# A change to a kernel

A Trainium2 kernel in raw Bass. Each change is traced through the code before it is run; then its result is given, and at the end why.

## The inputs

From the reference program:

~~~python
kernel_name = 'mk_macaron_d1_jaxref_r8_72c62c'
~~~

The reference program's inputs, by name, type and shape:

~~~text
L0_attn_x: float32 [4, 512, 256]
L0_attn_wq_codes: float32 [256, 2048]
L0_attn_wq_scales: float32 [8, 2048]
L0_attn_bq: float32 [2048]
L0_attn_wk_codes: float32 [256, 2048]
L0_attn_wk_scales: float32 [8, 2048]
L0_attn_bk: float32 [2048]
L0_attn_wv_codes: float32 [256, 2048]
L0_attn_wv_scales: float32 [8, 2048]
L0_attn_bv: float32 [2048]
L0_attn_wo_codes: float32 [2048, 256]
L0_attn_wo_scales: float32 [64, 256]
L0_attn_bo: float32 [256]
L0_ffn_router_w: float32 [16, 256]
L0_ffn_gate_w: float32 [16, 256, 128]
L0_ffn_up_w: float32 [16, 256, 128]
L0_ffn_down_w: float32 [16, 128, 256]
L0_ffn_shared_gate_w: float32 [256, 256]
L0_ffn_shared_up_w: float32 [256, 256]
L0_ffn_shared_down_w: float32 [256, 256]
~~~

## The kernel

This version passes the check below. Parts that the changes do not touch are left out, as marked.

~~~python
from contextlib import ExitStack
import concourse.bass as bass
from concourse import mybir
P = 128
F32 = mybir.dt.float32
F32R = mybir.dt.float32r
BF16 = mybir.dt.bfloat16
I32 = mybir.dt.int32
U32 = mybir.dt.uint32
ALU = mybir.AluOpType
ACT = mybir.ActivationFunctionType
AX_X = mybir.AxisListType.X
SP_ENGINE = mybir.EngineType.SP
PE_ENGINE = mybir.EngineType.PE
B, S, D = 4, 512, 256
NTOK = B * S
NT = NTOK // P
KT = D // P
H, HD = 16, 128
QB = S // P
NE, TOPK, FE, FS = 16, 2, 128, 256
HG = 4
NG = H // HG
UNITS = B * H
LN_EPS = 1e-5
ROOT_SEED = float(0x5F3759DF)
SM_SCALE = float(HD) ** -0.5
REGION = NTOK + P
SPARE = NE * REGION
XROWS = SPARE + P
ROW = D + 1
FILL = P * NE // P
NR = 48
NPAIR = NR // 2
W_SH = KT * 2 * FS + (FS // P) * D
W_EX = KT * 2 * FE + D
CH = W_EX
SH_CHUNKS = W_SH // CH
NCHUNK = SH_CHUNKS + NE
STAGES = 3
RESULTS = 3
EARLY = (1, 2)
FIRST_PRE = 3
SECOND_PRE = 9
PART = 2 * HD
PARTS_G = 4 * HG
C_ID, C_IOTA, C_J, C_S = 0, 128, 144, 176
C_LE = C_S + 2 * NE + 1
C_T = C_LE + NE * NE
C_FILL = C_T + 2
C_ROW = C_FILL + 2
C_N = C_ROW + NPAIR + NR // 6
GROUPS = (1, 3) + 5 * (4,)
FIRST_RUN = 4
assert ((QB - 1) * S * TOPK - NE * (P - 1)) / P > 2 * FIRST_RUN - 1
O_XT = 0
O_SH = O_XT + 2 * KT * NTOK
O_Z = O_SH + 2 * W_SH
O_SMALL = O_Z + NE * 2 * W_EX
R_WORDS = O_SMALL + 3072
Y_WORDS = NT * ROW
O_PM = Y_WORDS
O_RAW = O_PM + QB * S
WORK = O_RAW + STAGES * CH
def wait(eng, sem, value):
    if value > 0:
        eng.wait_ge(sem, value)
class Carver:
    def __init__(self, tensor, start=0):
        self.t, self.at = tensor, start
    def cut(self, words):
        a = self.t[:, self.at:self.at + words]
        self.at += words
        return a
class Steps:
    def __init__(self, eng, sem):
        self.eng, self.sem, self.n = eng, sem, 0
    def did(self, ins):
        ins.then_inc(self.sem, 1)
        self.n += 1
    def settle(self):
        self.eng.wait_ge(self.sem, self.n)
    def link(self, ins):
        self.did(ins)
        self.settle()
class Views:
    pass
SEMAPHORES = (
    "cst_in rw_in rw tri b_in bo_in bo bias w_hi w_lo e_in dv av pool_steps "
    "pre_in pre_mul pre_out "
    "rstd0 rstda rstd1 ve0 vea ve1 lnact xn_act0 xn_acta xn_act1 xn_dve0 xn_dvea xn_dve1 xn_pool1 "
    "xt0 xta xt1 xt_hi0 xt_hia xt_hi1 xt_lo0 xt_loa xt_lo1 "
    "lg0 lg1 lg_sb rk_sb l_read0 l_read1 hot0 hot1 e2 rank0 rank1 cnt pos0 pos1 posp meta xn2 "
    "tt row behind fill0 gpos empty scat0 scat_a scat_b scat_2 scat_3 toff0 toff1 weighted comb1p "
    "gu silu h h_hi h_lo dn x_add "
    "r_xt r_xhi r_xlo r_gu r_silu r_h r_ht "
    "r_hhi r_hlo r_dn r_ev comb0 comb1 out "
    "wprep q k v s t o y q_hi q_lo k_hi k_lo v_hi v_lo max exp rsum norm norm_act t_hi t_lo o_hi o_lo y_add"
# ... lines 99 to 232 left out
def shared_banks(f, step):
    return (6, 0) if f == 0 and step < EARLY[0] else (0, 6)
def shared_place(m, f, k):
    if k < 2 * EARLY[f]:
# ... lines 237 to 246 left out
START.update({u: ("V", u + 3) for u in range(13, UNITS - 3)})
# ... lines 248 to 258 left out
def sync_program(nc, sp, t, m, s):
# ... lines 260 to 290 left out
    def tile_loads(f):
# ... lines 292 to 300 left out
        for group in GROUPS:
# ... lines 302 to 308 left out
            for p, word in enumerate(words, done):
                places = ((word & 511) * P, (word >> 9) * P)
# ... lines 311 to 344 left out
    sp.wait_ge(s["comb0"], B)
# ... lines 346 to 358 left out
    def expert(e):
        sp.dma_start(m.We[:, e].bitcast(F32).rearrange("p l n -> p (l n)"), m.w_dram[e]).then_inc(s["e_in"], 16)
# ... lines 361 to 365 left out
    sp.wait_ge(s["o"], UNITS - 4)
    for e in (2, 3, 4):
        expert(e)
    for hh in range(HG - 1):
        sp.wait_ge(s["k"], UNITS - 3 + hh)
        sp.wait_ge(s["q"], UNITS - 3 + hh)
        sp.wait_ge(s["y"], UNITS - 3 + hh)
        expert(8 + hh)
    sp.wait_ge(s["s"], 4 * UNITS)
    sp.wait_ge(s["o"], UNITS)
    for e in (5, 6, 7, 12, 13, 14, 15):
        expert(e)
    sp.wait_ge(s["y"], UNITS)
# ... lines 379 to 394 left out
def pool_program(nc, pool, m, s):
# ... lines 396 to 439 left out
    def gather(b):
        wait(pool, s["comb0"], b)
# ... lines 442 to 455 left out
        if q == QB - 1:
            pool.wait_ge(s["behind"], 1)
            pool.wait_ge(s["xt_hi0"], KT * QB)
            nc.gpsimd.indirect_dma_start(
                out=m.xs_words, out_offset=bass.IndirectOffsetOnAxis(ap=m.fill[:, 0:1], axis=0),
                in_=m.any_rows, in_offset=None).then_inc(s["fill0"], 16)
        to_experts(0, q, 1, rows_of(q), sent, D)
    st = Steps(pool, s["pool_steps"])
    pool.wait_ge(s["b_in"], 16)
    nc.gpsimd.tensor_scalar(m.bias[:, 0, :], m.bias[:, 0, :], SM_SCALE, None, ALU.mult).then_inc(s["bias"], 1)
    values = [("v", i) for i in range(HG)]
    others = [(a, i) for i in range(HG) for a in "qko"]
    def part_of(g, kind, hh):
        return g * PARTS_G + (hh if kind == "v" else HG + 3 * hh + "qko".index(kind))
    def scaled(g, kind, hh):
        n = part_of(g, kind, hh)
        pool.wait_ge(m.raw_in[n % 4], 16 * (n // 4 + 1))
        codes, scales = m.raw[:, 0, n % 4, :], m.raw[:, 1, n % 4, :]
        if kind == "q":
            st.link(nc.gpsimd.tensor_scalar(scales, scales, SM_SCALE, None, ALU.mult))
        st.link(nc.gpsimd.tensor_tensor(codes, codes, scales, ALU.mult))
    def halved(g, kind, hh):
        codes = m.raw[:, 0, part_of(g, kind, hh) % 4, :]
        if kind == "v":
            wait(pool, s["v"], 16 * g - 16)
            hi, lo = (m.Wv[:, g % 2, l, :, hh * HD:(hh + 1) * HD] for l in range(2))
            src = codes.rearrange("p (k n) -> p k n", k=KT)
        else:
            hi, lo = (m.Wh[:, hh, "qko".index(kind), l, :] for l in range(2))
            src = codes
            if g > 0:
                pool.wait_ge(s["y" if kind == "o" else kind], 16 * g - 3 + hh)
        st.link(nc.gpsimd.tensor_copy(hi, src))
        nc.gpsimd.tensor_tensor(lo, src, hi.bitcast(F32), ALU.subtract).then_inc(s["wprep"], 1)
    def weights(g, kinds):
        for kind, hh in kinds:
            scaled(g, kind, hh)
            halved(g, kind, hh)
    def presplit(e):
        pool.wait_ge(s["pre_in"], 16 * (e + 1))
        wait(pool, s["pre_out"], 16 * e)
        src = m.pre_raw[:, e % 2, :]
        hi, lo = (m.pre_w[:, l, :].bitcast(F32R) for l in range(2))
        nc.gpsimd.tensor_copy(hi, src).then_inc(s["pre_mul"], 1)
        pool.wait_ge(s["pre_mul"], 2 * e + 1)
        nc.gpsimd.tensor_tensor(lo, src, m.pre_w[:, 0, :], ALU.subtract).then_inc(s["pre_mul"], 1)
    for kind, hh in values:
        scaled(0, kind, hh)
    pool.wait_ge(s["r_dn"], NPAIR)
    for kind, hh in values[:3]:
        halved(0, kind, hh)
    for sem in m.put:
        pool.wait_ge(sem, 16 * (NPAIR // RESULTS))
    pool.wait_ge(s["gpos"], 2 * TOPK)
    gather(0)
    halved(0, *values[3])
    weights(0, others[:2])
    gather(1)
    weights(0, others[2:])
    gather(2)
    weights(1, values)
    gather(3)
    for e in range(FIRST_PRE):
        presplit(e)
    weights(1, others)
    pool.wait_ge(s["bo_in"], 16)
    pool.wait_ge(s["y_add"], B)
    for b in range(B):
        xb = m.X[:, QB * b:QB * b + QB, :]
        nc.gpsimd.tensor_tensor(xb, xb, m.bo.unsqueeze(1).broadcast_to([P, QB, D]), ALU.add).then_inc(s["bo"], 1)
    for e in range(FIRST_PRE, SECOND_PRE):
        presplit(e)
    weights(2, values + others)
    for e in range(SECOND_PRE, NE):
        presplit(e)
    weights(3, values + others)
    pool.wait_ge(s["pre_out"], 16 * NE)
    pool.wait_ge(s["bo"], B)
    def normalize(q):
        pool.wait_ge(s["rstd1"], q + 1)
        for i in range(QB * q, QB * q + QB):
            nc.gpsimd.tensor_scalar(m.rows[:, i, 0:D], m.X[:, i, :], m.mv[:, i, 0:1], m.rstd[:, 0, i:i + 1],
                                    ALU.subtract, ALU.mult).then_inc(s["xn_pool1"], 1)
        pool.wait_ge(s["xn_pool1"], QB * (q + 1))
    rank = m.rk_sb.rearrange("p (t e) -> p t e", e=NE).unsqueeze(1).broadcast_to([P, TOPK, QB, NE])
    def positions(q):
        g, hot = nc.gpsimd, m.hot[:, q % 2]
        pool.wait_ge(s["rk_sb"], q + 1)
        st.link(g.tensor_tensor(hot, hot, rank, ALU.mult))
        for n in (8, 4, 2, 1):
            st.link(g.tensor_tensor(hot[:, :, :, 0:n], hot[:, :, :, 0:n], hot[:, :, :, n:2 * n], ALU.add))
        g.tensor_copy(m.pos[:, :, QB * q:QB * q + QB], hot[:, :, :, 0]).then_inc(s["posp"], 1)
    normalize(0)
    normalize(1)
    positions(0)
    pool.wait_ge(s["empty"], 16 * (NE + 2))
    scatter(0)
    normalize(2)
    st.link(nc.gpsimd.tensor_copy(m.rows_2[:, 0:QB, 0:D], m.rows[:, 2 * QB:3 * QB, 0:D]))
    positions(1)
    scatter(1)
    scatter(2)
    scatter(3)
    results()
    pool.wait_ge(s["x_add"], 2 * QB + 4)
    xb = m.X[:, QB:2 * QB, :]
    for k in range(TOPK):
        pool.wait_ge(s["weighted"], k + 1)
        ins = nc.gpsimd.tensor_tensor(xb, xb, m.yw[:, k], ALU.add)
        if k == 0:
# ... lines 566 to 568 left out
def act_program(nc, act, m, s):
# ... lines 570 to 594 left out
    split = iter(range(NCHUNK))
# ... lines 596 to 599 left out
    def shared(f, k):
        act.wait_ge(s["gu"], 2 * QB * f + k + 1)
        wait(act, s["h_lo"], 2 * QB * f + k - 1)
        nc.scalar.activation(shared_place(m, f, k), halves(bank[4 + k % 2][:]), ACT.Silu).then_inc(s["silu"], 1)
    def shared_hi(f, k):
        act.wait_ge(s["h"], 2 * QB * f + k + 1)
        wait(act, s["dn"], 2 * QB * f + 2 * (k // 2))
        nc.scalar.activation(halves(m.hT[:, k % 2, 0, :]), shared_place(m, f, k), ACT.Copy).then_inc(s["h_hi"], 1)
# ... lines 608 to 658 left out
    shared(0, 0)
    split_hi(1)
    shared_hi(0, 0)
    xt_his(0, 3, 0)
    split_hi(3)
    shared(0, 1)
    split_hi(2)
    shared_hi(0, 1)
# ... lines 667 to 672 left out
    for k in range(2 * EARLY[0], last[0]):
        shared(0, k)
        shared_hi(0, k)
    for k in last:
        shared(0, k)
# ... lines 678 to 680 left out
    for k in last:
        shared_hi(0, k)
# ... lines 683 to 705 left out
    def extra(event):
# ... lines 707 to 709 left out
        elif kind in ("Ta", "T1"):
            xt_hi(kind[1], *at, 0)
        elif kind == "L1":
# ... lines 713 to 724 left out
        exp_(u, 1)
        norm(u, 0)
        norm(u, 1)
        behind()
        exp_(u, 2)
        exp_(u, 3)
    act.wait_ge(s["bias"], 1)
    qk_hi(1, m.kT, "k", 0, 1)
    qk_hi(0, m.qT, "q", 0, 0)
    v_hi(0, 4)
    exp_(0, 0)
    exp_(0, 1)
    norm(0, 0)
    v_hi(1, 5)
    norm(0, 1)
    exp_(0, 2)
    exp_(0, 3)
    v_hi(2, 6)
    v_hi(3, 7)
    for u in range(UNITS):
        more = u + 1 < UNITS
        if u in START:
            extra(START[u])
        elif more:
            qk_hi(0, m.qT, "q", u + 1, 0)
        t_hi(u, 0)
        t_hi(u, 1)
        if more:
            qk_hi(1, m.kT, "k", u + 1, 1)
            if u in START:
                qk_hi(0, m.qT, "q", u + 1, 0)
        if u in MID:
            extra(MID[u])
        t_hi(u, 2)
        t_hi(u, 3)
        if u in RSTD and RSTD[u][0] == "a":
            b = RSTD[u][1]
            normalize("a", b, xna(b), range(QB))
        if more:
            softmax(u + 1, lambda: behind(u))
        else:
            behind(u)
        if u in STATS:
            rstd(*STATS[u])
        act.wait_ge(s["o"], u + 1)
        wait(act, s["y"], u)
        h = HG * group_of(u) + u % HG
        nc.scalar.activation(m.oT[:, 0, :], bank[1][:], ACT.Identity, bias=m.bias[:, 2, h:h + 1],
                             scale=1.0).then_inc(s["o_hi"], 1)
        if u in STATS_END:
            rstd(*STATS_END[u])
    rstd("1", 3)
    normalize("1", 3, rows_of(3), (2, 3))
    xt_his("1", 3, 2)
    second_rows(3, m.rows_2[:, QB:2 * QB, :])
    choice_weights(1)
    for k in range(2 * EARLY[1]):
        shared(1, k)
        shared_hi(1, k)
    tiles(1)
    for k in range(2 * EARLY[1], 2 * QB):
        shared(1, k)
        shared_hi(1, k)
    act.wait_ge(m.y_last[1], 16 + 32)
    for k in range(TOPK):
        for i in range(QB):
            ins = nc.scalar.activation(m.yw[:, k, i, :], m.yx[:, 1, k, i, :], ACT.Copy, scale=m.wt[:, k, QB + i:QB + i + 1])
        ins.then_inc(s["weighted"], 1)
def dve_program(nc, dve, m, s):
    X, bank = m.X, m.bank
    v_ = nc.vector
    st = Steps(dve, s["dv"])
    te3 = lambda a: a.rearrange("p (t e) -> p t e", e=NE)
    def block_statistics(q, i):
        st.did(v_.bn_stats(m.stats[:, i, :], X[:, QB * q + i, :]))
    def statistics(ph, q):
        for i in range(QB):
            block_statistics(q, i)
        all_blocks(q)
    def all_blocks(q):
        st.settle()
        for i in range(QB):
            st.did(v_.bn_aggr(m.mv[:, QB * q + i, :], m.stats[:, i, :]))
        st.settle()
    def variance(ph, q):
        v_.tensor_scalar(m.ln[:, q % 2, 0, :], m.mv[:, QB * q:QB * q + QB, 1], LN_EPS, None, ALU.add)\
            .then_inc(s[f"ve{ph}"], 1)
    lnact = [0]
    def rstd(ph, q):
        ve, r0, a, b = (m.ln[:, q % 2, i, :] for i in range(4))
        tiles = slice(QB * q, QB * q + QB)
        lnact[0] += 2
        dve.wait_ge(s["lnact"], lnact[0])
        dve.wait_ge(s[f"ve{ph}"], q + 1 - (ph == "a"))
        st.link(v_.scalar_tensor_tensor(out=a, in0=ve, scalar=-0.5, in1=r0, op0=ALU.mult, op1=ALU.mult))
        st.link(v_.tensor_tensor(b, a, r0, ALU.mult))
        st.link(v_.scalar_tensor_tensor(out=m.rstd[:, 0, tiles], in0=b, scalar=1.5, in1=r0, op0=ALU.add, op1=ALU.mult))
        v_.scalar_tensor_tensor(out=m.rstd[:, 1, tiles], in0=m.mv[:, tiles, 0], scalar=-1.0,
                                in1=m.rstd[:, 0, tiles], op0=ALU.mult, op1=ALU.mult).then_inc(s[f"rstd{ph}"], 1)
    def root(ph, q):
        ve, r0, a, b = (m.ln[:, q % 2, i, :] for i in range(4))
        tiles = slice(QB * q, QB * q + QB)
        st.link(v_.tensor_scalar(ve, m.mv[:, tiles, 1], LN_EPS, None, ALU.add))
        st.link(v_.tensor_scalar(a.bitcast(I32), ve.bitcast(I32), 1, None, ALU.logical_shift_right))
        st.link(v_.tensor_scalar(r0.bitcast(I32), a.bitcast(I32), -1.0, ROOT_SEED, ALU.mult, ALU.add))
        for new in (r0, r0, m.rstd[:, 0, tiles]):
            st.link(v_.scalar_tensor_tensor(out=a, in0=ve, scalar=-0.5, in1=r0, op0=ALU.mult, op1=ALU.mult))
            st.link(v_.tensor_tensor(b, a, r0, ALU.mult))
            st.link(v_.scalar_tensor_tensor(out=new, in0=b, scalar=1.5, in1=r0, op0=ALU.add, op1=ALU.mult))
        v_.scalar_tensor_tensor(out=m.rstd[:, 1, tiles], in0=m.mv[:, tiles, 0], scalar=-1.0,
                                in1=m.rstd[:, 0, tiles], op0=ALU.mult, op1=ALU.mult).then_inc(s[f"rstd{ph}"], 1)
    def normalize(ph, q, dst, tiles):
        for i in tiles:
            n = QB * q + i
# ... lines 839 to 845 left out
    split = iter(range(NCHUNK))
# ... lines 847 to 946 left out
    def shared_h(f, k):
        shared_mul(f, k)
        shared_lo(f, k)
    def shared_mul(f, k):
        dve.wait_ge(s["silu"], 2 * QB * f + k + 1)
        sg = shared_place(m, f, k)
        v_.tensor_tensor(sg, halves(bank[shared_banks(f, k // 2)[0] + k % 2][:]), sg, ALU.mult).then_inc(s["h"], 1)
    def shared_lo(f, k):
        j, sg = k % 2, shared_place(m, f, k)
        dve.wait_ge(s["h_hi"], 2 * QB * f + k + 1)
        v_.tensor_tensor(halves(m.hT[:, j, 1, :]), sg, halves(m.hT[:, j, 0, :].bitcast(F32)), ALU.subtract)\
            .then_inc(s["h_lo"], 1)
    def shared_add(f, step):
        for i in range(2):
            dve.wait_ge(s["dn"], 2 * QB * f + 2 * step + i + 1)
            x2 = X[:, QB * step + 2 * i:QB * step + 2 * i + 2, :].rearrange("p t d -> p (t d)")
            v_.scalar_tensor_tensor(out=x2, in0=bank[shared_banks(f, step)[1] + i][:], scalar=0.5, in1=x2, op0=ALU.mult, op1=ALU.add)\
                .then_inc(s["x_add"], 1)
# ... lines 965 to 986 left out
    def combine_block(b, k, i):
        if i == 0:
            dve.wait_ge((m.y_first, m.y_in)[k][b], 16 * QB)
            if k == 0:
                dve.wait_ge(s["x_add"], 2 * (b + 1))
# ... lines 992 to 995 left out
        if k == 1 and i == QB - 1:
            ins.then_inc(s["comb0"], 1)
# ... lines 998 to 1002 left out
    def combined(b):
        dve.wait_ge(s["comb0"], b + 1)
# ... lines 1005 to 1021 left out
    variance("0", 1)
    dve.wait_ge(s["rw"], 1)
    v_.tensor_tensor(m.rw[:, :, 1, :], m.rwT[:], m.rw[:, :, 0, :].bitcast(F32), ALU.subtract).then_inc(s["rw"], 1)
    xt_los("0", 0, 0)
    rstd("0", 1)
    dve.wait_ge(s["cst_in"], 48)
    st.link(v_.tensor_copy(m.A[0:1, 0, :], m.cst[0:1, C_S:C_S + NE]))
    st.did(v_.tensor_copy(m.tri[:], m.tri_one[:, 0:P]))
    v_.tensor_copy(m.one[:], m.tri_one[:, P:2 * P]).then_inc(s["tri"], 1)
    st.did(v_.tensor_copy(m.begin, c1[:, C_S:C_S + 2 * NE + 1]))
    choose(0, 0, L0)
    dve.wait_ge(m.x_in[2], 16)
    statistics("0", 2)
    variance("0", 2)
    positions(0, 0, K0)
    xt_los("0", 1, 0)
    rstd("0", 2)
    split_lo(3)
    choose(0, 1, L0)
    dve.wait_ge(m.x_in[3], 16)
    statistics("0", 3)
    variance("0", 3)
    positions(0, 1, K0)
    xt_los("0", 2, 0)
    rstd("0", 3)
    split_lo(3)
    choose(0, 2, L0)
    shared_mul(0, 0)
    split_lo(1)
    shared_lo(0, 0)
    positions(0, 2, K0)
    xt_los("0", 3, 0)
    split_lo(3)
    choose(0, 3, L0)
    shared_mul(0, 1)
    split_lo(2)
    shared_lo(0, 1)
    positions(0, 3, K0)
    split_lo(2)
    counted(0, CNT)
    behind()
    tables(0)
    shared_add(0, 0)
    tables_row(0)
    split_lo(2)
    shifts()
    split_lo(NCHUNK)
    tiles(0)
    xna = lambda b: m.xna[:, b % 2]
    shared_h(0, 2)
    shared_h(0, 3)
    shared_mul(0, 4)
    combine_half(0, 0)
    shared_lo(0, 4)
    shared_add(0, 1)
    shared_h(0, 5)
    combine_half(0, 1)
    combined(0)
    statistics("a", 0)
    root("a", 0)
    dve.wait_ge(s["rstda"], 1)
    normalize("a", 0, xna(0), (0, 1))
    shared_mul(0, 6)
    shared_mul(0, 7)
    xt_los("a", 0, 2)
    shared_lo(0, 6)
    shared_lo(0, 7)
    def v_lo(n, bk=0):
        dve.wait_ge(s["v_hi"], n + 1)
        par = n // 4 % 2
        v_.tensor_tensor(m.V[:, par, 1, n % 4, :], bank[bk][:], m.V[:, par, 0, n % 4, :].bitcast(F32), ALU.subtract)\
            .then_inc(s["v_lo"], 1)
    def bias_lo(bk, dst, name, u, which):
        h = HG * group_of(u) + u % HG
        dve.wait_ge(s[f"{name}_hi"], u + 1)
        v_.scalar_tensor_tensor(out=dst[:, 1, :], in0=bank[bk][:], scalar=m.bias[:, which, h:h + 1],
                                in1=dst[:, 0, :].bitcast(F32), op0=ALU.add, op1=ALU.subtract)\
            .then_inc(s[f"{name}_lo"], 1)
    def max_(u, qb):
        dve.wait_ge(s["s"], 4 * u + (qb + 1))
        wait(dve, s["exp"], 4 * u + qb - 3)
        v_.reduce_max(m.mx[:, qb:qb + 1], bank[2 + qb % 2][:], AX_X, negate=True).then_inc(s["max"], 1)
    def rsum(u, qb):
        dve.wait_ge(s["exp"], 4 * u + (qb + 1))
        wait(dve, s["norm_act"], 2 * u)
        v_.reciprocal(m.ri[:, qb:qb + 1], m.sm[:, qb:qb + 1]).then_inc(s["rsum"], 1)
    def norm(u, qb):
        dve.wait_ge(s["rsum"], 4 * u + (qb + 1))
        v_.tensor_scalar(m.Pm[:, qb, :], m.Pm[:, qb, :], m.ri[:, qb:qb + 1], None, ALU.mult).then_inc(s["norm"], 1)
    def t_lo(u, kb):
        dve.wait_ge(s["t_hi"], 4 * u + (kb + 1))
        v_.tensor_tensor(m.PT[:, 1, kb, :], bank[4 + kb % 2][:], m.PT[:, 0, kb, :].bitcast(F32), ALU.subtract)\
            .then_inc(s["t_lo"], 1)
    def y_add(it):
        b = it % B
        dve.wait_ge(s["y"], 4 * it + 4)
        if B <= it < 2 * B:
            dve.wait_ge(s["bo"], b + 1)
        for i in range(2):
            x2 = X[:, QB * b + 2 * i:QB * b + 2 * i + 2, :].rearrange("p t d -> p (t d)")
            ins = v_.tensor_tensor(x2, bank[6 + i][:], x2, ALU.add)
            if i == 0:
                st.did(ins)
        ins.then_inc(s["y_add"], 1)
    def extra(event):
        kind, *at = event
        if kind == "V":
            v_lo(*at)
        elif kind in ("Ta", "T1"):
            xt_lo(kind[1], *at, 0)
    def block_taken(u, i):
        ph, q = STATS[u]
        if i == 0:
            if ph == "a":
                combined(q)
            else:
                dve.wait_ge(s["y_add"], 13 + q)
# ... lines 1139 to 1176 left out
    shared_add(0, 2)
# ... lines 1178 to 1182 left out
    rsum(0, 1)
    v_lo(1, 5)
    combine_block(1, 0, 1)
    max_(0, 2)
    max_(0, 3)
    shared_add(0, 3)
    for qb in range(2, QB):
        rsum(0, qb)
        norm(0, qb)
    combine_block(1, 0, 2)
    combine_block(1, 0, 3)
    v_lo(2, 6)
    v_lo(3, 7)
    for u in range(UNITS):
        more = u + 1 < UNITS
        if u in START:
            extra(START[u])
        elif more:
            bias_lo(0, m.qT, "q", u + 1, 0)
        t_lo(u, 0)
        t_lo(u, 1)
        if u in RSTD:
            rstd(*RSTD[u])
        if more:
            bias_lo(1, m.kT, "k", u + 1, 1)
            if u in START:
                bias_lo(0, m.qT, "q", u + 1, 0)
        if u >= 4 and u % 4 == 0:
            y_add(u // 4 - 1)
        if u in MID:
            extra(MID[u])
        if more:
            softmax(u + 1, lambda kb: t_lo(u, kb))
        else:
            t_lo(u, 2)
            t_lo(u, 3)
            choose(1, 2, lg4(bank[3][:, 0:2 * QB * NE]))
        bias_lo(1, m.oT, "o", u, 2)
        if u in STATS_END:
            ph, q = STATS_END[u]
            dve.wait_ge(s["y_add"], 13 + q)
            st.settle()
            statistics(ph, q)
            variance(ph, q)
    positions(1, 2, K0)
    y_add(UNITS // 4 - 1)
    dve.wait_ge(s["y_add"], UNITS // 4)
    st.settle()
    statistics("1", 3)
    variance("1", 3)
    rstd("1", 3)
    dve.wait_ge(s["rstd1"], QB)
    normalize("1", 3, m.rows[:, 3 * QB:4 * QB, :], (0, 1))
    xt_los("1", 3, 2)
    choose(1, 3, L0)
    positions(1, 3, K0)
    counted(1, CNT)
    tables(1)
    shared_h(1, 0)
    tables_row(1)
    shared_h(1, 1)
    choice_weights(1)
    shared_add(1, 0)
    for step in range(1, EARLY[1]):
        shared_h(1, 2 * step)
        shared_h(1, 2 * step + 1)
        shared_add(1, step)
    tiles(1)
    def combine(b):
        dve.wait_ge(m.y_last[b], 16 + 32)
        dve.wait_ge(s["x_add"], 2 * QB + 2 * (b + 1))
        for k in range(TOPK):
            for i in range(QB):
                n = QB * b + i
                ins = v_.scalar_tensor_tensor(out=X[:, n, :], in0=m.yx[:, b, k, i, :], scalar=m.wt[:, k, n:n + 1],
                                              in1=X[:, n, :], op0=ALU.mult, op1=ALU.add)
                if k == 1 and i % 2 == 1:
                    ins.then_inc(s["comb1"], 1)
                else:
                    st.did(ins)
            if k == 0:
                st.settle()
    late = iter(range(2 * EARLY[1], 2 * QB))
    for k in late:
        shared_h(1, k)
        if k == 2 * QB - 2:
            break
    combine(0)
    for step in range(EARLY[1], QB - 1):
        shared_add(1, step)
    for k in late:
        shared_h(1, k)
    shared_add(1, QB - 1)
    combine(2)
    combine(3)
def product(nc, out, pairs, first=True):
    n = len(pairs)
    for i, (ah, al, bh, bl) in enumerate(pairs):
        nc.tensor.matmul(out, ah, bh, start=(i == 0 and first), stop=False)
        nc.tensor.matmul(out, ah, bl, start=False, stop=False)
        last = nc.tensor.matmul(out, al, bh, start=False, stop=(i == n - 1))
    return last
def pe_program(nc, pe, m, s):
    bank, xT, ident = m.bank, m.xT, m.ident
    def transposed(ph, q, kt, bk, src):
        for i in range(QB):
            last = nc.tensor.transpose(bank[bk][:, i * P:(i + 1) * P], src[:, i, kt * P:(kt + 1) * P], ident)
        last.then_inc(s[f"xt{ph}"], 1)
    rows_of = lambda q: m.rows[:, QB * q:QB * q + QB, :]
    xna = lambda b: m.xna[:, b % 2]
    def logits(f, q, out):
        n = 2 * NE
        for kt in range(KT):
            pe.wait_ge(s[f"xt_lo{f}"], KT * q + kt + 1)
            both, hi = m.rw[:, kt].rearrange("p l e -> p (l e)"), m.rw[:, kt, 0, :]
            for i in range(QB):
                tok = slice(q * S + i * P, q * S + (i + 1) * P)
                if kt == 0:
                    nc.tensor.matmul(out[:, i * n:(i + 1) * n], xT[:, 0, kt, tok], both, start=i == 0, stop=False)
                nc.tensor.matmul(out[:, i * n:i * n + NE], xT[:, 1, kt, tok], hi, start=False, stop=False)
                if kt > 0:
                    last = nc.tensor.matmul(out[:, i * n:(i + 1) * n], xT[:, 0, kt, tok], both, start=False,
                                            stop=i == QB - 1)
        last.then_inc(s[f"lg{f}"], 1)
    def ranks(f, q, out):
        pe.wait_ge(s[f"hot{f}"], q + 1)
        flat = m.A[:].rearrange("p t e -> p (t e)")
        at = (1 + QB * q) * NE
        nc.tensor.matmul(out, m.tri[:], flat[:, at:at + 64], start=True, stop=False)
        for back in range(QB * q + QB, 1, -1):
            a = max(0, back - 1 - QB * q) * NE
            nc.tensor.matmul(out[:, a:64], m.one[:], flat[:, at - back * NE + a:at - back * NE + 64],
                             start=False, stop=False)
        nc.tensor.matmul(out, m.one[:], flat[:, at - NE:at - NE + 64], start=False, stop=True)\
            .then_inc(s[f"rank{f}"], 1)
    def counts(f, out):
        for r, end in enumerate((NT - QB, NT)):
            for i in range(end):
                last = nc.tensor.matmul(out[:, r * NE:(r + 1) * NE], m.one[:], m.A[:, i + 1, :], start=(i == 0),
                                        stop=(i == end - 1))
        last.then_inc(s["cnt"], 1)
    def tables_row(f):
        pe.wait_ge(s["tt"], f + 1)
        at, row = TABLE[0], m.cst[:, C_ROW:C_ROW + NPAIR + NR // 6]
        nc.tensor.matmul(bank[2][0:1, at:at + NPAIR], m.tt[:, 1:2], row[:, 0:NPAIR], start=True, stop=True)
        nc.tensor.matmul(bank[2][0:1, at + NPAIR:TABLE[1]], m.tt[:, 0:1], row[:, NPAIR:], start=True, stop=True)\
            .then_inc(s["row"], 1)
    Wg = [m.Wsh[:, l, 0:W_SH - 2 * D].rearrange("p (k g n) -> p k g n", k=KT, g=2) for l in range(2)]
    Wd = [m.Wsh[:, l, W_SH - 2 * D:W_SH].rearrange("p (j n) -> p j n", j=2) for l in range(2)]
    def gate_up(f, k):
        step, j = k // 2, k % 2
        wait(pe, s["h"], 2 * QB * f + k - 1)
        tok = slice(step * S, (step + 1) * S)
        for g, out in ((0, bank[4 + j]), (1, bank[shared_banks(f, step)[0] + j])):
            last = product(nc, out[:], [(Wg[0][:, kt, g, j * P:(j + 1) * P], Wg[1][:, kt, g, j * P:(j + 1) * P],
                                         xT[:, 0, kt, tok], xT[:, 1, kt, tok]) for kt in range(KT)])
        last.then_inc(s["gu"], 1)
    def down(f, step):
        pe.wait_ge(s["h_lo"], 2 * QB * f + step * 2 + 2)
        for i in range(2):
            wait(pe, s["x_add"], 2 * QB * f + 2 * (step - 1) + i + 1)
            for qb in (2 * i, 2 * i + 1):
                tok = slice(qb * P, (qb + 1) * P)
                last = product(nc, bank[shared_banks(f, step)[1] + i][:, (qb % 2) * D:(qb % 2 + 1) * D],
                               [(m.hT[:, j, 0, tok], m.hT[:, j, 1, tok], Wd[0][:, j, :], Wd[1][:, j, :])
                                for j in range(2)])
            last.then_inc(s["dn"], 1)
    def tile_words(f):
        pe.wait_ge(s[f"toff{f}"], 2)
        _, word = nc.values_load_multi_w_load_instructions(
            m.words[0:1, :], engines=[PE_ENGINE], min_val=0, max_val=(1 << 24) - 1)
        return word
    def tiles(f, word):
        def expert(tile):
            return pe.snap((word[tile // 6] >> (4 * (tile % 6))) & (NE - 1), min_val=0, max_val=NE - 1)
        for p in range(-1, NPAIR + 2):
            if p + 1 < NPAIR:
                b = (p + 1) % 2
                wait(pe, s["r_xlo"], NPAIR * f + p)
                pe.wait_ge(m.xs_in[(p + 1) % (NT // 2)], XS_F * f + 32 * ((p + 1) // (NT // 2) + 1))
                for j in range(2):
                    i = 2 * (p + 1) + j
                    for kt in range(KT):
                        at = (j * KT + kt) * P
                        last = nc.tensor.transpose(bank[b][:, at:at + P], m.rows[:, i % NT, kt * P:(kt + 1) * P], ident)
                last.then_inc(s["r_xt"], 1)
            if 0 <= p < NPAIR:
                b = p % 2
                es = [expert(2 * p + j) for j in range(2)]
                if f == 0:
                    pe.wait_ge(s["w_lo"], NCHUNK)
                pe.wait_ge(s["r_xlo"], NPAIR * f + p + 1)
                wait(pe, s["r_h"], NPAIR * f + p - 1)
                for j in range(2):
                    gu = [[m.We[:, bass.ds(es[j], 1), l, kt * 2 * FE:(kt + 1) * 2 * FE].rearrange("p a n -> p (a n)")
                           for l in range(2)] for kt in range(KT)]
                    last = product(nc, bank[2 + b][:, j * 2 * FE:(j + 1) * 2 * FE],
                                   [(m.xsT[:, b, 0, j, kt * P:(kt + 1) * P], m.xsT[:, b, 1, j, kt * P:(kt + 1) * P],
                                     gu[kt][0], gu[kt][1]) for kt in range(KT)])
                last.then_inc(s["r_gu"], 1)
            if 0 <= p - 1 < NPAIR:
                b = (p - 1) % 2
                pe.wait_ge(s["r_h"], NPAIR * f + p)
                wait(pe, s["r_hlo"], NPAIR * f + p - 2)
                for j in range(2):
                    last = nc.tensor.transpose(bank[4 + b][:, j * P:(j + 1) * P], m.hr[:, b, j, :], ident)
                last.then_inc(s["r_ht"], 1)
            if 0 <= p - 2:
                b = p % 2
                es = [expert(2 * (p - 2) + j) for j in range(2)]
                pe.wait_ge(s["r_hlo"], NPAIR * f + p - 1)
                wait(pe, s["r_ev"], NPAIR * f + p - 3)
                for j in range(2):
                    dw = [m.We[:, bass.ds(es[j], 1), l, KT * 2 * FE:W_EX].rearrange("p a n -> p (a n)")
                          for l in range(2)]
                    last = product(nc, bank[6 + b][:, j * D:(j + 1) * D],
                                   [(m.hrT[:, b, 0, j * P:(j + 1) * P], m.hrT[:, b, 1, j * P:(j + 1) * P],
                                     dw[0], dw[1])])
                last.then_inc(s["r_dn"], 1)
    pe.wait_ge(s["cst_in"], 48)
    L0, K0 = bank[2][:, 0:2 * QB * NE], bank[3][:, 0:QB * NE]
    CNT = bank[2][:, 2 * QB * NE:2 * QB * NE + 2 * NE]
    def first(q):
        pe.wait_ge(s["xn_act0"], QB * (q + 1) - 2)
        pe.wait_ge(s["xn_dve0"], 2)
        for kt in range(KT):
            wait(pe, s["xt_lo0"], KT * (q - 1) + kt + 1)
            transposed("0", q, kt, kt, rows_of(q))
    def first_logits(q):
        wait(pe, s["l_read0"], q)
        logits(0, q, L0)
    def first_ranks(q):
        wait(pe, s["pos0"], q)
        ranks(0, q, K0)
    first(0)
    pe.wait_ge(s["rw"], 2)
    first_logits(0)
    first(1)
    pe.wait_ge(s["tri"], 1)
    first_ranks(0)
    first_logits(1)
    first(2)
    first_ranks(1)
    pe.wait_ge(s["w_lo"], SH_CHUNKS)
    gate_up(0, 0)
    first_logits(2)
    first(3)
    first_ranks(2)
    gate_up(0, 1)
# ... lines 1432 to 1435 left out
    down(0, 0)
    tables_row(0)
    word = tile_words(0)
    pe.wait_ge(s["x_add"], 2 * EARLY[0])
    tiles(0, word)
    gate_up(0, 2)
    gate_up(0, 3)
    pe.wait_ge(s["r_ev"], NPAIR)
    gate_up(0, 4)
    down(0, 1)
    gate_up(0, 5)
    gate_up(0, 6)
    down(0, 2)
    gate_up(0, 7)
# ... lines 1450 to 1488 left out
    def out_proj(u):
# ... lines 1490 to 1492 left out
        if hh == 0:
            wait(pe, s["y_add"], u // 4)
# ... lines 1495 to 1502 left out
    def extra(event):
# ... lines 1504 to 1506 left out
        elif kind == "Ta":
# ... lines 1508 to 1510 left out
        elif kind == "T1":
# ... lines 1512 to 1514 left out
        elif kind == "L1":
# ... lines 1516 to 1518 left out
    def read(event):
# ... lines 1520 to 1522 left out
        elif kind == "V":
            pe.wait_ge(s["v_lo"], at[0] + 1)
        elif kind in ("Ta", "T1"):
            pe.wait_ge(s["xt_lo" + kind[1]], KT * at[0] + at[1] + 1)
        elif kind == "L1":
# ... lines 1528 to 1542 left out
    down(0, 3)
    pe.wait_ge(s["x_add"], 2 * QB)
# ... lines 1545 to 1554 left out
        held[0] = ("Q", u)
    for u in range(UNITS):
        more = u + 1 < UNITS
        if more:
            hh1 = (u + 1) % HG
            ready = group_of(u + 1) * PARTS_G + (HG + 3 * hh1 + 2)
        if u in START:
            in_bank_0(START[u])
        elif more:
            pe.wait_ge(s["wprep"], ready)
            queries(u + 1)
        pe.wait_ge(s["norm_act"], 2 * u + 2)
        pe.wait_ge(s["norm"], 2 * u + 2)
        if u == 0:
            pe.wait_ge(s["v_lo"], 2)
        trans(u, 0)
        trans(u, 1)
        if more:
            pe.wait_ge(s["wprep"], ready)
            wait(pe, s["o_lo"], u)
            proj(u + 1, 1, 1, "k")
            if u in START:
                queries(u + 1)
        if u > 0:
            out_proj(u - 1)
        if u in MID:
            in_bank_0(MID[u])
        trans(u, 2)
        trans(u, 3)
        if more:
            pe.wait_ge(s["k_lo"], u + 2)
            pe.wait_ge(s["q_lo"], u + 2)
            scores(u + 1, 0)
            scores(u + 1, 1)
        if u in BEHIND:
            in_bank_0(BEHIND[u])
        if not more:
            logits(1, 2, bank[3][:, 0:2 * QB * NE])
        pe.wait_ge(s["v_lo"], 4 * (u // 4) + 4)
        for kb in range(QB):
            pv(u, kb)
            if more and kb == 1:
                scores(u + 1, 2)
                scores(u + 1, 3)
    pe.wait_ge(s["l_read1"], 3)
    ranks(1, 2, K0)
    out_proj(UNITS - 1)
    gate_up(1, 0)
    gate_up(1, 1)
    pe.wait_ge(s["xn_act1"], 2)
    pe.wait_ge(s["xn_dve1"], 2)
    transposed("1", 3, 0, 2, rows_of(3))
    pe.wait_ge(s["pos1"], 1)
    transposed("1", 3, 1, 3, rows_of(3))
    logits(1, 3, L0)
    ranks(1, 3, K0)
    pe.wait_ge(s["l_read1"], QB)
    counts(1, CNT)
    tables_row(1)
    pe.wait_ge(s["y_add"], UNITS // 4)
    if EARLY[1] == 1:
        word = tile_words(1)
    down(1, 0)
    for step in range(1, EARLY[1]):
        gate_up(1, 2 * step)
        gate_up(1, 2 * step + 1)
        if step + 1 == EARLY[1]:
            word = tile_words(1)
        down(1, step)
    pe.wait_ge(s["x_add"], 2 * QB + 2 * EARLY[1])
    pe.wait_ge(s["e_in"], 16 * NE)
    tiles(1, word)
    gate_up(1, 2 * EARLY[1])
    gate_up(1, 2 * EARLY[1] + 1)
    pe.wait_ge(s["r_ev"], 2 * NPAIR)
    for step in range(EARLY[1], QB):
        if step + 1 < QB:
            gate_up(1, 2 * step + 2)
        down(1, step)
        if step + 1 < QB:
            gate_up(1, 2 * step + 3)
def _constants(np):
    c = np.zeros((P, C_N), np.float32)
    c[:, C_ID:C_ID + P] = np.eye(P)
    c[:, C_IOTA:C_IOTA + NE] = np.arange(NE)
    c[:, C_J:C_J + NE] = P * np.arange(1, NE + 1) - 0.5
    c[:, C_J + NE:C_J + 2 * NE] = P * np.arange(NE)
    c[:, C_S:C_S + NE] = REGION * np.arange(NE)
    c[:, C_S + 2 * NE] = SPARE
    c[:, C_LE:C_LE + NE * NE] = np.tril(np.ones((NE, NE))).reshape(-1)
    tile = np.arange(NR)
    c[:, C_T] = np.arange(P)
    c[:, C_T + 1] = P * np.arange(P)
    c[:, C_FILL] = np.arange(P) // 8
    c[:, C_FILL + 1] = REGION * (np.arange(P) // 8) + FILL * (np.arange(P) % 8)
    c[tile, C_ROW + tile // 2] = np.where(tile % 2 == 0, 1 / P, 512 / P)
    c[tile, C_ROW + NPAIR + tile // 6] = 16.0 ** (tile % 6)
    return c
def kernel(**inputs):
    import numpy as np
    import concourse.bacc as bacc
    from concourse import mybir as _mybir
    from concourse.bass_utils import run_bass_kernel_spmd
    a = {k: np.asarray(v) for k, v in inputs.items()}
    f = {k[len("L0_ffn_"):]: v for k, v in a.items() if k.startswith("L0_ffn_")}
    w = {k[len("L0_attn_"):]: v for k, v in a.items() if k.startswith("L0_attn_")}
    def rows(x):
        return x.reshape(-1, P, x.shape[-1]).transpose(1, 0, 2)
    shared = [np.concatenate([rows(f["shared_gate_w"]), rows(f["shared_up_w"])], -1).reshape(P, -1),
              rows(f["shared_down_w"]).reshape(P, -1)]
    experts = [np.concatenate([np.concatenate([rows(f["gate_w"][e]), rows(f["up_w"][e])], -1).reshape(P, -1),
                               f["down_w"][e]], -1) for e in range(NE)]
    def part(kind, h):
        cd, sc = w[f"w{kind}_codes"], w[f"w{kind}_scales"]
        if kind == "o":
            return cd[h * P:(h + 1) * P], sc[4 * h:4 * h + 4]
        return (rows(cd[:, h * HD:(h + 1) * HD]).reshape(P, -1),
                sc[:, h * HD:(h + 1) * HD].reshape(KT, 4, HD).transpose(1, 0, 2).reshape(4, -1))
    parts = []
    for g in range(NG):
        parts += [part("v", HG * g + i) for i in range(HG)]
        parts += [part(k, HG * g + i) for i in range(HG) for k in "qko"]
    arrays = {
        "x": w["x"].reshape(NTOK, D),
        "consts": _constants(np),
        "tri_one": np.concatenate([np.triu(np.ones((P, P)), 1), np.ones((P, P))], -1).astype(np.float32),
        "empty": np.tile(np.concatenate([np.zeros((P, D)), np.ones((P, 1))], -1).astype(np.float32), (1, REGION // P)),
        "target": (np.arange(TOPK)[None, :, None] * NTOK + np.arange(NT)[None, None, :] // QB * S
                   + np.arange(P)[:, None, None] * QB + np.arange(NT)[None, None, :] % QB).astype(np.int32).reshape(P, -1),
        "router": rows(f["router_w"].T).reshape(P, -1),
        "ffn_w": np.concatenate(shared + experts, -1),
        "parts": np.stack([np.concatenate([codes, np.repeat(scales, 32, axis=0)], -1) for codes, scales in parts]),
        "attn_bias": np.concatenate([w[k].reshape(H, HD).T for k in ("bq", "bk", "bv")], -1),
        "bo": w["bo"].reshape(1, D),
    }
    arrays = {k: np.ascontiguousarray(v) for k, v in arrays.items()}
# ... lines 1691 to 1697 left out
~~~

## The check

Each version is built for the chip and then run in the instruction-level simulator with its race detector on. The run must end, and the outputs must be finite and agree with the reference within bounds. A version can fail by a data race, a semaphore race, a deadlock, NaN or inf, wrong values, a read of memory that it has not written, or a refusal by the build. The simulator fills memory that was never written with NaN and refuses most reads of bytes that still belong to an earlier tile.

## Change 1, to the kernel above

~~~diff
--- before.py
+++ after.py
@@ -508,6 +508,7 @@
         pool.wait_ge(sem, 16 * (NPAIR // RESULTS))
     pool.wait_ge(s["gpos"], 2 * TOPK)
     gather(0)
+    pool.wait_ge(s["comb0"], 1)
     halved(0, *values[3])
     weights(0, others[:2])
     gather(1)
@@ -777,10 +778,15 @@
     normalize("1", 3, rows_of(3), (2, 3))
     xt_his("1", 3, 2)
     second_rows(3, m.rows_2[:, QB:2 * QB, :])
+    shared(1, 0)
+    shared_hi(1, 0)
+    shared(1, 1)
+    shared_hi(1, 1)
     choice_weights(1)
-    for k in range(2 * EARLY[1]):
-        shared(1, k)
-        shared_hi(1, k)
+    shared(1, 2)
+    shared_hi(1, 2)
+    shared(1, 3)
+    shared_hi(1, 3)
     tiles(1)
     for k in range(2 * EARLY[1], 2 * QB):
         shared(1, k)
@@ -1074,8 +1080,9 @@
     combine_half(0, 0)
     shared_lo(0, 4)
     shared_add(0, 1)
-    shared_h(0, 5)
+    shared_mul(0, 5)
     combine_half(0, 1)
+    shared_lo(0, 5)
     combined(0)
     statistics("a", 0)
     root("a", 0)
@@ -1234,19 +1241,19 @@
     dve.wait_ge(s["rstd1"], QB)
     normalize("1", 3, m.rows[:, 3 * QB:4 * QB, :], (0, 1))
     xt_los("1", 3, 2)
+    shared_h(1, 0)
+    shared_h(1, 1)
     choose(1, 3, L0)
     positions(1, 3, K0)
+    shared_mul(1, 2)
     counted(1, CNT)
     tables(1)
-    shared_h(1, 0)
+    shared_add(1, 0)
     tables_row(1)
-    shared_h(1, 1)
+    shared_lo(1, 2)
+    shared_h(1, 3)
     choice_weights(1)
-    shared_add(1, 0)
-    for step in range(1, EARLY[1]):
-        shared_h(1, 2 * step)
-        shared_h(1, 2 * step + 1)
-        shared_add(1, step)
+    shared_add(1, 1)
     tiles(1)
     def combine(b):
         dve.wait_ge(m.y_last[b], 16 + 32)
@@ -1262,17 +1269,13 @@
                     st.did(ins)
             if k == 0:
                 st.settle()
-    late = iter(range(2 * EARLY[1], 2 * QB))
-    for k in late:
-        shared_h(1, k)
-        if k == 2 * QB - 2:
-            break
+    shared_h(1, 4)
+    shared_h(1, 5)
+    shared_h(1, 6)
+    shared_add(1, 2)
+    shared_h(1, 7)
+    shared_add(1, 3)
     combine(0)
-    for step in range(EARLY[1], QB - 1):
-        shared_add(1, step)
-    for k in late:
-        shared_h(1, k)
-    shared_add(1, QB - 1)
     combine(2)
     combine(3)
 def product(nc, out, pairs, first=True):
@@ -1371,6 +1374,8 @@
                 es = [expert(2 * p + j) for j in range(2)]
                 if f == 0:
                     pe.wait_ge(s["w_lo"], NCHUNK)
+                elif p == 0:
+                    pe.wait_ge(s["e_in"], 16 * NE)
                 pe.wait_ge(s["r_xlo"], NPAIR * f + p + 1)
                 wait(pe, s["r_h"], NPAIR * f + p - 1)
                 for j in range(2):
@@ -1607,32 +1612,25 @@
     pe.wait_ge(s["pos1"], 1)
     transposed("1", 3, 1, 3, rows_of(3))
     logits(1, 3, L0)
+    gate_up(1, 2)
     ranks(1, 3, K0)
     pe.wait_ge(s["l_read1"], QB)
     counts(1, CNT)
+    pe.wait_ge(s["y_add"], UNITS // 4)
+    down(1, 0)
+    gate_up(1, 3)
     tables_row(1)
-    pe.wait_ge(s["y_add"], UNITS // 4)
-    if EARLY[1] == 1:
-        word = tile_words(1)
-    down(1, 0)
-    for step in range(1, EARLY[1]):
-        gate_up(1, 2 * step)
-        gate_up(1, 2 * step + 1)
-        if step + 1 == EARLY[1]:
-            word = tile_words(1)
-        down(1, step)
-    pe.wait_ge(s["x_add"], 2 * QB + 2 * EARLY[1])
-    pe.wait_ge(s["e_in"], 16 * NE)
+    word = tile_words(1)
+    down(1, 1)
+    pe.wait_ge(s["x_add"], 2 * QB + 4)
     tiles(1, word)
-    gate_up(1, 2 * EARLY[1])
-    gate_up(1, 2 * EARLY[1] + 1)
+    gate_up(1, 4)
+    gate_up(1, 5)
     pe.wait_ge(s["r_ev"], 2 * NPAIR)
-    for step in range(EARLY[1], QB):
-        if step + 1 < QB:
-            gate_up(1, 2 * step + 2)
-        down(1, step)
-        if step + 1 < QB:
-            gate_up(1, 2 * step + 3)
+    gate_up(1, 6)
+    down(1, 2)
+    gate_up(1, 7)
+    down(1, 3)
 def _constants(np):
     c = np.zeros((P, C_N), np.float32)
     c[:, C_ID:C_ID + P] = np.eye(P)
~~~

### Trace

1. The hunks, in order.
 - Pool: `pool.wait_ge(s["comb0"], 1)` is added after `gather(0)`.
 - Scalar: shared chunks (1,0) and (1,1) move ahead of `choice_weights(1)`; (1,2) and (1,3) stay behind it. This touches `silu`, `h_hi`, banks 4 and 5, and `hT[:, j, 0]`.
 - Vector: `shared_lo(0, 5)` moves behind `combine_half(0, 1)`.
 - Vector tail: `shared_h(1,0)` and `(1,1)` go ahead of `choose(1, 3, L0)`, `shared_mul(1,2)` ahead of `counted`, `shared_add(1,0)` ahead of `tables_row`, then `shared_lo(1,2)` and `shared_h(1,3)`.
 - Vector end: chunks 4 to 7 and adds 2 and 3 all precede `combine(0)`.
 - Tensor: the `e_in` wait moves into `tiles` at `p == 0`; `gate_up(1,2)`, `down(1,0)` and `gate_up(1,3)` are interleaved with ranks, counts and `tables_row`; the late loop is unrolled.

2. Can the new Pool wait hang? `comb0` reaches 1 at the last block of `combine_half(0, 1)`, after waits on `m.y_first`/`m.y_in` of batch 0 and `x_add` of 2. `gather(0)` is already issued, and `gather(1)` itself does `wait(pool, s["comb0"], 1)`. The remaining question is whether Vector needs `wprep` to get there. Its path is `shared_mul(0, 5)`, needing `silu` 6, which needs `gate_up(0, 5)`. The printed PE lines up to that call contain no `wprep` wait, so this wait only comes earlier than one already present.

3. Does moving `shared_lo(0, 5)` hang? `gate_up(0, 6)` waits for h = 0+6-1 = 5, and `gate_up(0, 7)` for 6, met by `shared_mul(0, 5)`. `down(0, 2)` waits for h_lo = 6 and stalls until `shared_lo(0, 5)`. `combine_half(0, 1)` needs no `dn` beyond what `x_add` 2 took. Scalar `shared(0, 6)` waits for h_lo = 5, set by `shared_lo(0, 4)`. No cycle appears.
 Could `gather(1)`, freed by `comb0` = 1, overwrite the chunk-5 place before the low half reads it? The place's lines are left out. However, chunks 6 and 7 were already multiplied and split after `comb0` = 1, so places of that late kind live beside `gather(1)`; whether chunk 5's exact place does is not printed.

4. Tail, f = 1, so bases are 8 and `shared_banks` gives (0, 6). PE: `gate_up(1,0)` writes banks 4 and 0, `gate_up(1,1)` 5 and 1; then transposes into banks 2 and 3, `logits(1,3)`, and the new `gate_up(1,2)` on banks 4 and 0. Its wait is `h` ≥ 8+2-1 = 9. `h` = 9 is `shared_mul(1,0)`, which read bank 0 after `silu` 9, the Scalar read of bank 4. Both reads are therefore finished, and the PSUM page's bank × quadrant collision is excluded by this wait.

5. Can that `h` ≥ 9 be met? Vector runs `shared_h(1,0)` right after `xt_los("1", 3, 2)`, ahead of `choose`. It needs `silu` 9, and Scalar now issues that after `second_rows(3, ...)`, whose waits are not printed but whose place in the queue is unchanged. `shared(1,0)` waits for `gu` 9 and h_lo 7; `shared_hi(1,0)` for `h` 9 and `dn` 8, all of the first phase. `shared_h(1,1)` is the same with `gu` 10, h_lo 8, `dn` 8. Vector then reaches `choose(1,3)`, so `hot1` and `l_read1` follow and PE gets through `ranks(1,3)` and `counts`.

6. `shared_mul(1,2)` stands before `counted`. It needs `silu` 11. Scalar issues `shared(1,2)` after `choice_weights(1)`, whose body is left out. In the passing order Scalar finished `choice_weights` before its first f = 1 chunk, and Vector then stood at `shared_h(1,0)` after `tables(1)`. The new order requires it to finish with Vector only through `positions(1,3)`. A wait on anything from `counted` or `tables` would hang; `choose` runs earlier and the name suggests its results suffice, but the lines are unseen. The other waits close: `gu` 11 from `gate_up(1,2)`, h_lo 9 from `shared_lo(1,0)`.

7. `hT` slot 0 is reused by chunk 2. `shared_hi(1,2)` waits for `h` 11 and `dn` 8+2 = 10, both halves of `down(1,0)`. `down(1,0)` waits for h_lo 10, from `shared_h(1,1)`, and `x_add` 7 and 8. It is issued after `counts`, so Vector's `counted` and `tables` do not wait on it. `shared_lo(1,2)` needs `h_hi` 11, which carries `dn` 10. Had Vector placed `shared_lo(1,2)` before `counted`, PE would still have reached `down(1,0)` unaided.

8. Next PE runs `gate_up(1,3)` with `h` ≥ 10: bank 1 was read by `shared_mul(1,1)` and bank 5 by its Silu. Then `tables_row(1)` waits for `tt` 2, from `tables(1)`, and writes bank 2. Vector meanwhile does `shared_add(1,0)` on `dn` 9 and 10, then `tables_row`. Bank 2's counts were read before `tt`. `tile_words(1)` waits for `toff1` 2; Vector may run through `shared_lo(1,2)` and `shared_h(1,3)` (`gu` 12 and `dn` 10 already issued) and `choice_weights`, so even a late increment there is reachable. `down(1,1)` needs h_lo 12 and `x_add` 9 and 10; all present.

9. Are X rows still being read when `shared_add(1,0)` writes blocks 0 to 3? `dn` 9 comes from PE after `logits(1,3)`, behind the last transposes, and Vector itself passed `y_add` 16. It moves only past `tables_row`, which the add does not touch.

10. `tiles(1)`: `x_add` 12 precedes it, so banks 6 and 7 are free. Banks 0 and 1 were read before h_lo 12, and bank 2 before `toff1`. The first `m.We` operand is in the `0 <= p` branch; with p = 0 the new `pe.wait_ge(s["e_in"], 16 * NE)` stands above the matmuls. At p = -1 and the start of p = 0 only `m.rows` is transposed, under `xs_in`. The down weights come at p = 2. The full total 256 covers all sixteen DMAs.

11. Late part: `gate_up(1,4)` needs `h` 11, (1,5) 12, then `r_ev` 48, (1,6) 13. `down(1,2)` needs h_lo 14 and `x_add` 11 and 12. `shared_hi(1,6)` needs `dn` 14, which `down(1,2)` gives. Vector's `shared_h(1,6)`, add 2 (`x_add` 14), `shared_h(1,7)`, add 3 follow; `down(1,3)` needs h_lo 16 and `x_add` 13 and 14. No wait there uses `comb1`. `combine(0)` to `combine(3)` need 10, 14 and 16, all reached; Pool needs 12.

12. Weighing: every printed wait has an earlier producer, and no new bank overlap was found. The riskiest new access is `gate_up(1,2)` rewriting banks 4 and 0 early, closed by `wait(pe, s["h"], 2 * QB * f + k - 1)` at 9. What remains is the unseen Scalar `choice_weights` wait (a hang) and the unseen `shared_place` aliasing (a race). The forecast is a pass.

Verdict before the run: it passes the check (chance of passing: 80 in 100).

### Result

The version passed the check.

## Why change 1 passed

A near version deadlocked:

~~~text
DeadlockException: Deadlock detected!
simulate(): machine quiescent with 42 timeline(s) still parked — deadlock:
  core 0 I-10233: parked on SemWait { wait: SyncWait { sync_type: semaphore, id: 175, ant_name: Some("h_hi"), wait_mode: sem_ge_imm, wait_value: Some(15), wait_reg: None }, receive_overhead_ns: 7 }
  core 0 I-1812: parked on SemWait { wait: SyncWait { sync_type: semaphore, id: 191, ant_name: Some("comb1"), wait_mode: sem_ge_imm, wait_value: Some(1), wait_reg: None }, receive_overhead_ns: 0 }
[cut]
~~~

From that version to this one (the hunks that bear on the fault; 4 others are left out):

~~~diff
--- before.py
+++ after.py
@@ -40,5 +40,5 @@
 STAGES = 3
 RESULTS = 3
-EARLY = (1, 1)
+EARLY = (1, 2)
 FIRST_PRE = 3
 SECOND_PRE = 9
@@ -1235,17 +1242,17 @@
     normalize("1", 3, m.rows[:, 3 * QB:4 * QB, :], (0, 1))
     xt_los("1", 3, 2)
+    shared_h(1, 0)
+    shared_h(1, 1)
     choose(1, 3, L0)
     positions(1, 3, K0)
+    shared_mul(1, 2)
     counted(1, CNT)
     tables(1)
-    shared_h(1, 0)
+    shared_add(1, 0)
     tables_row(1)
-    shared_h(1, 1)
+    shared_lo(1, 2)
+    shared_h(1, 3)
     choice_weights(1)
-    shared_add(1, 0)
-    for step in range(1, EARLY[1]):
-        shared_h(1, 2 * step)
-        shared_h(1, 2 * step + 1)
-        shared_add(1, step)
+    shared_add(1, 1)
     tiles(1)
     def combine(b):
@@ -1263,15 +1270,11 @@
             if k == 0:
                 st.settle()
-    late = iter(range(2 * EARLY[1], 2 * QB))
-    for k in late:
-        shared_h(1, k)
-        if k == 2 * QB - 2:
-            break
+    shared_h(1, 4)
+    shared_h(1, 5)
+    shared_h(1, 6)
+    shared_add(1, 2)
+    shared_h(1, 7)
+    shared_add(1, 3)
     combine(0)
-    for step in range(EARLY[1], QB - 1):
-        shared_add(1, step)
-    for k in late:
-        shared_h(1, k)
-    shared_add(1, QB - 1)
     combine(2)
     combine(3)
@@ -1608,30 +1613,23 @@
     transposed("1", 3, 1, 3, rows_of(3))
     logits(1, 3, L0)
+    gate_up(1, 2)
     ranks(1, 3, K0)
     pe.wait_ge(s["l_read1"], QB)
     counts(1, CNT)
+    pe.wait_ge(s["y_add"], UNITS // 4)
+    down(1, 0)
+    gate_up(1, 3)
     tables_row(1)
-    pe.wait_ge(s["y_add"], UNITS // 4)
-    if EARLY[1] == 1:
-        word = tile_words(1)
-    down(1, 0)
-    for step in range(1, EARLY[1]):
-        gate_up(1, 2 * step)
-        gate_up(1, 2 * step + 1)
-        if step + 1 == EARLY[1]:
-            word = tile_words(1)
-        down(1, step)
-    pe.wait_ge(s["x_add"], 2 * QB + 2 * EARLY[1])
-    pe.wait_ge(s["e_in"], 16 * NE)
+    word = tile_words(1)
+    down(1, 1)
+    pe.wait_ge(s["x_add"], 2 * QB + 4)
     tiles(1, word)
-    gate_up(1, 2 * EARLY[1])
-    gate_up(1, 2 * EARLY[1] + 1)
+    gate_up(1, 4)
+    gate_up(1, 5)
     pe.wait_ge(s["r_ev"], 2 * NPAIR)
-    for step in range(EARLY[1], QB):
-        if step + 1 < QB:
-            gate_up(1, 2 * step + 2)
-        down(1, step)
-        if step + 1 < QB:
-            gate_up(1, 2 * step + 3)
+    gate_up(1, 6)
+    down(1, 2)
+    gate_up(1, 7)
+    down(1, 3)
 def _constants(np):
     c = np.zeros((P, C_N), np.float32)
~~~

The most breakable place is the late shared chunks of the second phase. `shared_lo(1, 6)` waits for `h_hi` 8+6+1 = 15. Scalar's `shared_hi(1, 6)` first waits for `dn` 8+2·3 = 14, which `down(1, 2)` supplies. `down(1, 2)` waits for `x_add` 11 and 12, the increments of `shared_add(1, 1)`.

Here Vector issues `shared_add(1, 1)` before `tiles(1)`, and PE waits for `2 * QB + 4` = 12 before its tiles. So `down(1, 2)` can run while Vector waits in `shared_h(1, 6)`. `shared_add(1, 2)` then gives 13 and 14 for `down(1, 3)`.

In the near version `EARLY = (1, 1)`. Only `shared_add(1, 0)` came early (`x_add` 10), and the `late` loop ran `shared_h(1, 2)` to `shared_h(1, 6)` before `shared_add(1, 1)`. Vector waited for 15, Scalar for `dn` 14, PE for `x_add` 11, and 11 lay behind Vector's own wait. The message prints that `h_hi` 15. Its `comb1` 1 is likely a downstream wait, since `combine(0)` stood behind the stuck chunk.

The rule comes from the code: an in-order engine must not wait on a value that depends on its own later instruction. The kernel before change 1 had `EARLY[1]` = 2 as well, so its loop issued `shared_add(1, 1)` early.

The trace in hindsight. The forecast was right. Step 11 decided it, with step 10's `x_add` 12: it gives `down(1,2)` needing 11 and 12 and `shared_hi(1,6)` needing `dn` 14, the exact chain that broke the near version, though step 12 ranked bank reuse by `gate_up(1,2)` as riskier.

Step 9 is false in "It moves only past `tables_row`": `shared_add(1,0)` also moves ahead of `choice_weights(1)`, which stood before it and now follows it.

Step 6 rested on the unprinted `choice_weights`, partly on its order and a name; step 3 on the unprinted `shared_place`. The pass settles, in the simulator, that Scalar's `choice_weights(1)` needs nothing from `counted` or `tables`, and that chunk 5's place raises no race with `gather(1)`. A chip run: not run.

To carry over. When a software pipeline's accumulate step is moved relative to later chunks on an in-order engine, follow each chunk's buffer-reuse wait through the other engines and check that no link needs an accumulate issued later on that same engine.
